# A change to a kernel

A Trainium2 kernel in Tile. Each change is traced through the code before it is run; then its result is given, and at the end why.

## The inputs

The reference program's inputs, by name, type and shape:

~~~text
x: float32 [32, 128, 128]
ctx_1024: float32 [32, 128, 128]
mask_BxS2_bf1: bool [32, 128]
mask_BxS_ik0: int32 [32, 128]
L0_xattn_Wq: float32 [128, 128]
L0_xattn_bq: float32 [128]
L0_xattn_Wk: float32 [128, 128]
L0_xattn_bk: float32 [128]
L0_xattn_Wv: float32 [128, 128]
L0_xattn_bv: float32 [128]
L0_xattn_Wo: float32 [128, 128]
L0_xattn_bo: float32 [128]
L0_ffn_w_gate: float32 [128, 8]
L0_ffn_w1: float32 [8, 128, 512]
L0_ffn_w2: float32 [8, 512, 128]
L1_xattn_Wq: float32 [128, 1024]
L1_xattn_Wkv: float32 [128, 2048]
L1_xattn_Wout: float32 [1024, 128]
L1_xattn_bout: float32 [128]
L1_ffn_w1: float32 [128, 512]
L1_ffn_b1: float32 [512]
L1_ffn_w2: float32 [512, 128]
L1_ffn_b2: float32 [128]
~~~

## The kernel

This version passes the check below. Parts that the changes do not touch are left out, as marked.

~~~python
import heapq
import math
from contextlib import ExitStack
from types import SimpleNamespace
import concourse.bass as bass
import concourse.tile as tile
from concourse import mybir
from concourse.masks import make_identity
from concourse._compat import with_exitstack
F16 = mybir.dt.float16
F32 = mybir.dt.float32
I32 = mybir.dt.int32
# ... lines 13 to 16 left out
PSUM = bass.MemoryType.PSUM
# ... lines 18 to 28 left out
):
# ... lines 30 to 33 left out
    H = 16
# ... lines 35 to 40 left out
    TS = 256
    TJ = TS // 128
# ... lines 43 to 47 left out
    const = ctx.enter_context(tc.tile_pool(name="const", bufs=1))
# ... lines 49 to 51 left out
    pools = {}
    def open_psum(stack, **banks):
        for k, n in banks.items():
            pools[k] = stack.enter_context(tc.tile_pool(name=f"ps_{k}", bufs=n, space=PSUM))
    def bank(kind, shape, name, dt=F32):
        return pools[kind].tile(shape, dt, tag=kind, name=name)
    xs = const.tile([128, NT, 128], F32, name="xs")
    xf = x.rearrange("b s d -> (b s) d").rearrange("(t p) d -> p t d", p=128)
    of = out.rearrange("b s d -> (b s) d").rearrange("(t p) d -> p t d", p=128)
    def load_x(g):
        nc.sync.dma_start(xs[:, 4 * g : 4 * g + 4, :], xf[:, 4 * g : 4 * g + 4, :])
    ident = const.tile([128, 128], F32, name="ident")
    make_identity(nc, ident)
    identh = const.tile([128, 128], F16, name="identh")
    nc.vector.tensor_copy(identh, ident)
    ones2 = const.tile([2, 512], F16, name="ones2")
    nc.gpsimd.memset(ones2, 1.0)
    mhalf = const.tile([128, 4], F32, name="mhalf")
# ... lines 70 to 75 stand in the diff
        n = 1
        for d in shape[1:]:
            n *= d
        if len(shape) == 3:
            hif, lof = hi.rearrange("p a b -> p (a b)"), lo.rearrange("p a b -> p (a b)")
        else:
            hif, lof = hi, lo
        w = min(n, 512)
        for i, c in enumerate(range(0, n, w)):
            st = {}
# ... lines 86 to 88 left out
            def high(c=c, st=st):
                nc.scalar.activation(hif[:, c : c + w], st["w"], AF.Copy, scale=WS)
            def low(c=c, st=st):
                nc.vector.scalar_tensor_tensor(
                    lof[:, c : c + w], st["w"], WS, hif[:, c : c + w], ALU.mult, ALU.subtract
                )
            flow.chain(
                pos + step * i, (SP, DMA, load), (ACT, acost(w) + 0.04, high), (DVE, vcost(w), low),
                gives=[gives], bank="stage",
            )
        return hi, lo
    def load_bias_rows(flow, pos, pool, stage, src, n, name, scale, gives):
        rows = pool.tile([2, n], F16, name=f"{name}_rows")
        st = {}
# ... lines 103 to 105 left out
        def high():
            nc.scalar.activation(rows[0:1, :], st["b"], AF.Copy, scale=scale)
        def low():
            st["l"] = stage.tile([1, n], F16, tag=f"blo{n}", name=f"blo_{name}", bufs=1)
            nc.vector.scalar_tensor_tensor(st["l"], st["b"], scale, rows[0:1, :], ALU.mult, ALU.subtract)
        def place():
            nc.sync.dma_start(rows[1:2, :], st["l"])
        flow.chain(pos, (SP, DMA, load), (ACT, 0.2, high), (DVE, 0.2, low), (SP, DMA, place), gives=[gives], bank="bias")
        return rows
    def mm3(o, a, b, first=True, last=True):
        ah, al = a
        bh, bl = b
        nc.tensor.matmul(o, ah, bl, start=first, stop=False)
        nc.tensor.matmul(o, ah, bh, start=False, stop=False)
        nc.tensor.matmul(o, al, bh, start=False, stop=last)
    def split(hi, lo, src, scale=1.0):
        nc.scalar.activation(hi, src, AF.Copy, scale=scale)
        if scale == 1.0:
            nc.vector.tensor_tensor(lo, src, hi, ALU.subtract)
        else:
            nc.vector.scalar_tensor_tensor(lo, src, scale, hi, ALU.mult, ALU.subtract)
    def layer_norm(t0, n, name, st, on_act, need):
# ... lines 128 to 132 left out
        def aggr(j):
            def f():
                if j == 0:
                    st["mv"] = pools["ln"].tile([128, n, 2], F32, tag=f"mv{n}{name}", name=f"mv_{name}_{t0}")
                nc.vector.bn_aggr(st["mv"][:, j, :], st.pop("b6"))
            return f
        def var():
            rstd = pools["ln"].tile([128, n], F32, tag=f"rstd{n}{name}", name=f"rs_{name}_{t0}")
# ... lines 141 to 144 left out
        def shift():
            nb = pools["ln"].tile([128, n], F32, tag=f"nb{n}{name}", name=f"nb_{name}_{t0}")
            nc.vector.scalar_tensor_tensor(nb, st["mv"][:, :, 0], -1.0, st["rstd"], ALU.mult, ALU.mult)
            st["nb"] = nb
        def norm(j):
            def f():
                if j == 0:
                    st["xn"] = pools["ln"].tile([128, max(n, 2), 128], F32, tag=f"xn{max(n, 2)}{name}", name=f"xn_{name}_{t0}")[:, :n, :]
                xn, src = st["xn"][:, j, :], xs[:, t0 + j, :]
                if on_act:
                    nc.scalar.activation(
                        xn, src, AF.Identity, bias=st["nb"][:, j : j + 1], scale=st["rstd"][:, j : j + 1]
                    )
                else:
                    nc.gpsimd.tensor_scalar(
                        xn, src, st["mv"][:, j, 0:1], st["rstd"][:, j : j + 1], ALU.subtract, ALU.mult
# ... lines 161 to 165 left out
        ops += [(DVE, 0.07, var), (POOL, 0.96 if n == 4 else 0.63, root)]
        if on_act:
            return ops + [(DVE, 0.07, shift)] + [(ACT, 0.39, norm(j)) for j in range(n)]
        return ops + [(POOL, 0.98, norm(j)) for j in range(n)]
    def flip(t0, n, name, st):
        def turn():
            p = bank("mm", [128, 512], f"lnps_{name}_{t0}")
            for j in range(n):
                nc.tensor.transpose(p[:, 128 * j : 128 * j + 128], st["xn"][:, j, :], ident)
            st["tp"] = p
        def hi():
            h = pools["ln"].tile([128, 128 * max(n, 2)], F16, tag=f"xnh{max(n, 2)}", name=f"xnh_{name}_{t0}")[:, : 128 * n]
            nc.scalar.copy(h, st["tp"][:, : 128 * n])
            st["xh"] = h
        def lo():
            l = pools["ln"].tile([128, 128 * max(n, 2)], F16, tag=f"xnl{max(n, 2)}", name=f"xnl_{name}_{t0}")[:, : 128 * n]
# ... lines 182 to 197 stand in the diff
            self.ops, self.free, self.when, self.left, self.n = [], {}, {}, {}, 0
        def chain(self, pos, *ops, needs=(), gives=(), bank=None):
            prev = None
            for i, (eng, cost, fn, *more) in enumerate(ops):
                last = i == len(ops) - 1
                cost, lag = cost if isinstance(cost, tuple) else (cost, 0.0)
                o = SimpleNamespace(
                    pos=pos + 1e-3 * i, seq=self.n, eng=eng, cost=cost, lag=lag, fn=fn, prev=prev, start=None,
                    needs=list(more[0]) if more else [], gives=list(more[1]) if len(more) > 1 else [],
                    take=bank if i == 0 else None, drop=bank if last else None,
                )
                self.n += 1
                if i == 0:
                    o.needs += list(needs)
                if last:
                    o.gives += list(gives)
                for k in o.gives:
                    self.left[k] = self.left.get(k, 0) + 1
                self.ops.append(o)
                prev = o
        def run(self, window, cold=0.0):
            todo = sorted(self.ops, key=lambda o: (o.pos, o.seq))
            self.ops, front = [], 0
            ready = {e: [] for e in (PE, ACT, DVE, POOL, SP)}
            after, wait = {}, {}
            def arm(o, t, src):
                o.at = max(o.at, t + (0.12 if src == o.eng else 0.2))
                o.deps -= 1
                if o.deps == 0:
                    ready[o.eng].append(o)
                    heapq.heappush(events, o.at)
            events = [0.0] + list(self.free.values())
            for o in todo:
                o.at, o.deps = 0.0, 1
                if o.prev is not None and o.prev.start is None:
                    o.deps += 1
                    after.setdefault(o.prev.seq, []).append(o)
                elif o.prev is not None:
                    o.at = max(o.at, o.prev.start + o.prev.cost + o.prev.lag)
                for k in o.needs:
# ... lines 238 to 240 left out
                    else:
                        o.at = max(o.at, self.when[k] + 0.2)
# ... lines 243 to 246 left out
            while len(placed) < len(todo):
                if not events:
                    stuck = [o for o in todo if o.start is None and o.deps == 0][:8] or [o for o in todo if o.start is None][:8]
                    raise RuntimeError(f"stuck: {[(o.pos, o.eng, o.fn.__qualname__, o.needs) for o in stuck]}")
                t = heapq.heappop(events)
                for d in [d for d in drops if d[0] <= t]:
                    drops.remove(d)
                    self.room[d[1]] += 1
                while front < len(todo) and todo[front].start is not None:
                    front += 1
                limit = todo[front].pos + window if front < len(todo) else 0.0
                for e, queue in ready.items():
                    if self.free.get(e, 0.0) > t:
                        continue
                    best = None
                    for o in queue:
                        if o.at <= t and o.pos <= limit and (o.take is None or self.room[o.take] > 0):
                            if best is None or (o.pos, o.seq) < (best.pos, best.seq):
                                best = o
                    if best is None:
                        continue
                    o = best
                    queue.remove(o)
                    o.start = t
                    if e == PE and t < cold:
                        o.cost *= 2
                    placed.append(o)
                    if o.take is not None:
                        self.room[o.take] -= 1
                    self.free[e] = t + o.cost
                    end = t + o.cost + o.lag
                    heapq.heappush(events, self.free[e])
                    heapq.heappush(events, t)
                    if o.drop is not None:
# ... lines 281 to 290 left out
            for end, kind in drops:
                self.room[kind] += 1
            for o in sorted(placed, key=lambda o: (o.start, o.seq)):
                o.fn()
# ... lines 295 to 311 left out
    def route_init():
        def offsets():
            nc.gpsimd.iota(iot, [[-1, E]], base=E, channel_multiplier=0, allow_small_or_imprecise_dtypes=True)
            nc.gpsimd.iota(eoff, [[REG, E]], base=0, channel_multiplier=0, allow_small_or_imprecise_dtypes=True)
            nc.gpsimd.tensor_copy(bcur, eoff)
        def ranks():
            nc.gpsimd.memset(ltri, 1.0)
            nc.gpsimd.affine_select(
                out=ltri, in_=ltri, pattern=[[1, 128]], compare_op=ALU.is_gt, fill=0.0, base=0, channel_multiplier=-1
# ... lines 321 to 338 left out
    def route(flow, pos, t0, n):
        st = {}
# ... lines 341 to 354 left out
        def top(k):
# ... lines 356 to 362 left out
            def first():
# ... lines 364 to 453 left out
    open_psum(psa, mm=3, sq=2, st=2, av=1)
    flow = Flow(mm=3, sq=2, st=2, av=1, stage=3, bias=1)
    with ExitStack() as c0:
        wp = c0.enter_context(tc.tile_pool(name="w0", bufs=1))
        pools["ln"] = c0.enter_context(tc.tile_pool(name="ln0", bufs=2))
        sp = c0.enter_context(tc.tile_pool(name="s0", bufs=2))
        pp = c0.enter_context(tc.tile_pool(name="p0", bufs=4))
# ... lines 461 to 630 left out
        def maxes(flow, pos, g):
# ... lines 632 to 653 left out
            def turn():
                st["psm"] = bank("mm", [32, 512], f"psm_{g}", F16)
                for j in range(4):
                    nc.tensor.transpose(
                        st["psm"][:, 128 * j : 128 * j + 128], st["mab"][:, j, :, :].rearrange("q h a -> q (h a)"), identh
                    )
# ... lines 660 to 681 left out
        def attend(flow, pos, g):
            state = {}
# ... lines 684 to 697 left out
            def values(j, p):
                def f():
# ... lines 700 to 702 left out
                    av = state["av"]
# ... lines 704 to 710 left out
            def keep(j):
                def f():
                    ot = sp.tile([128, 4, 128], F32, tag="ot", name=f"ot_{g}_{j}")
# ... lines 714 to 716 left out
            def turn1(j):
                def f():
                    ot = state.pop(("ot", j))
                    pst = bank("mm", [128, 4, 4, 32], f"pst_{g}_{j}")
# ... lines 721 to 730 left out
            def scale(j):
                def f():
                    on = sp.tile([128, 4, 4, 8], F32, tag="on", name=f"on_{g}_{j}")
# ... lines 734 to 739 left out
            def turn2(j):
                def f():
                    on = state.pop(("on", j))
                    pst = bank("mm", [128, 512], f"pst_{g}_{j}")
# ... lines 744 to 746 left out
            def o_hi(j):
                def f():
                    state[("oh", j)] = sp.tile([128, 128], F16, tag="oh", name=f"oh_{g}_{j}")
                    nc.scalar.copy(state[("oh", j)], state[("t", j)][:, :128])
                return f
            def o_lo(j):
                def f():
                    state[("ol", j)] = sp.tile([128, 128], F16, tag="ol", name=f"ol_{g}_{j}")
                    nc.vector.tensor_tensor(state[("ol", j)], state.pop(("t", j))[:, :128], state[("oh", j)], ALU.subtract)
                return f
            def o_proj(j):
                def f():
                    pso = bank("mm", [128, 512], f"pso_{g}_{j}")
# ... lines 760 to 763 left out
            def resid(j):
                def f():
                    xt = xs[:, 4 * g + j, :]
# ... lines 767 to 794 left out
        def wprep(e, half):
# ... lines 796 to 800 left out
            def high():
                st["wt"] = stage.tile([128, 2, 512], F16, tag="wt", name=f"wt_{e}_{half}", bufs=2)
                nc.scalar.activation(st["wt"][:, 0, :], st["w"], AF.Copy, scale=WS)
            def low():
# ... lines 805 to 835 left out
        first, second, spare = route_init()
        flow.chain(-2, first, second, spare, gives=["rinit"])
        flow.chain(40, (POOL, 1.0, map_init), gives=["minit"])
        for g in range(G):
            base = 16.0 * g
# ... lines 841 to 849 left out
            for half in range(2):
                load, high, low, store = wprep(g, half)
# ... lines 852 to 862 left out
        tiles = tl([128, E], F32, "tiles")
# ... lines 864 to 898 left out
        flow.chain(pos, (DVE, 0.07, ends), needs=[("cnt", NT), "rinit"], gives=["endi"])
# ... lines 900 to 920 left out
    def expert_tiles(flow, pos, mo, wrow, rowi):
        st = {}
        wbuf = [mo.tile([128, 4, 512], F16, name=f"wbuf_{i}", bufs=1) for i in range(NBW)]
        def xload(t):
            def f():
                v = nc.sync.value_load(rowi[0:1, t : t + 1], min_val=0, max_val=NROW - TS)
                xt = mo.tile([128, TJ, 128], F32, tag="xt", name=f"xt_{t}", bufs=4)
# ... lines 928 to 935 left out
        def turn(t):
            def mm():
                xt = st.pop(("x", t))
                p = bank("mm", [128, 512], f"psxt_{t}")
                for j in range(TJ):
                    nc.tensor.transpose(p[:, 128 * j : 128 * j + 128], xt[:, j, :], ident)
                st[("p", t)] = p
            def high():
                hi = mo.tile([128, TS], F16, tag="xth", name=f"xth_{t}", bufs=3)
                nc.scalar.copy(hi, st[("p", t)][:, :TS])
                st[("hi", t)] = hi
            def low():
                lo = mo.tile([128, TS], F16, tag="xtl", name=f"xtl_{t}", bufs=3)
                hi = st.pop(("hi", t))
                nc.vector.tensor_tensor(lo, st.pop(("p", t))[:, :TS], hi, ALU.subtract)
                st[("t", t)] = (hi, lo)
            return mm, high, low
        def hidden(t, half):
            fs = slice(2 * half, 2 * half + 2)
            def mm():
                wb = wbuf[t % NBW]
                if half == 0:
                    st[("h", t)] = (
                        mo.tile([128, 4, TS], F16, tag="hh", name=f"hh_{t}"),
                        mo.tile([128, 4, TS], F16, tag="hl", name=f"hl_{t}"),
                    )
                psh = bank("st", [128, 2, TS], f"psh_{t}_{half}")
                for i in range(2):
                    c = slice(128 * (2 * half + i), 128 * (2 * half + i) + 128)
                    mm3(psh[:, i, :], (wb[:, 0, c], wb[:, 1, c]), st[("t", t)])
                st[("ps", t, half)] = psh
            def high():
                nc.scalar.activation(st[("h", t)][0][:, fs, :], st[("ps", t, half)], AF.Relu)
            def low():
                hh, hl = st[("h", t)]
                nc.vector.scalar_tensor_tensor(
                    hl[:, fs, :], st.pop(("ps", t, half)), 0.0, hh[:, fs, :], ALU.max, ALU.subtract
                )
            return mm, high, low
        def outp(t, j):
            def f():
# ... lines 977 to 981 left out
                tok = slice(128 * j, 128 * j + 128)
                for f_ in range(4):
                    c = slice(128 * f_, 128 * f_ + 128)
                    mm3(psy[:, j, :], (hh[:, f_, tok], hl[:, f_, tok]), (wb[:, 2, c], wb[:, 3, c]), first=f_ == 0, last=f_ == 3)
            return f
        def result(t):
            st[("yo", t)] = mo.tile([128, TJ, 128], F32, tag="y", name=f"y_{t}", bufs=3)
            nc.scalar.activation(st[("yo", t)], st.pop(("y", t))[:, :TJ, :], AF.Copy, scale=IWS * IWS)
        def store(t):
            nc.sync.dma_start(yd[TS * t : TS * t + TS, :].rearrange("(a p) d -> p a d", p=128), st.pop(("yo", t)))
        for t in range(NTILE):
            b = pos + t
            flow.chain(
                b - 3.0, (SP, (0.85, 2.0), xload(t)), needs=["xd", "map"] + ([("xt2", t - 3)] if t >= 3 else []),
                gives=[("xl", t)],
            )
            flow.chain(
                b - 2.5, (SP, (0.85, 3.5), wload(t)), needs=["wd", "map"] + ([("yo", t - NBW)] if t >= NBW else []),
                gives=[("wl", t)],
            )
            m, h, l = turn(t)
            flow.chain(
                b - 1.2, (PE, 0.22, m), (ACT, acost(TS), h), (DVE, vcost(TS), l),
                needs=[("xl", t)] + ([("hid", t - 2)] if t >= 2 else []), gives=[("xt2", t)], bank="mm",
            )
            for half in range(2):
                m, h, l = hidden(t, half)
                flow.chain(
                    b + 0.3 * half, (PE, mcost(6, TS), m, [], [("hid", t)]), (ACT, acost(512), h), (DVE, vcost(512), l),
                    needs=[("xt2", t), ("wl", t)] + ([("yo", t - 2)] if t >= 2 else []), gives=[("hh", t)], bank="st",
                )
            flow.chain(
                b + 1.05, (PE, mcost(12, 128), outp(t, 0)), (PE, mcost(12, 128), outp(t, 1), [], [("yo", t)]),
                (ACT, acost(256), lambda t=t: result(t)), needs=[("hh", t)], gives=[("yr", t)], bank="sq",
            )
            flow.chain(b + 1.4, (SP, DMA, lambda t=t: store(t)), needs=[("yr", t)], gives=["yd"])
# ... lines 1018 to 1024 stand in the diff
        xp = c0.enter_context(tc.tile_pool(name="x1", bufs=2))
        vp = c0.enter_context(tc.tile_pool(name="v1", bufs=1))
        c1 = c0.enter_context(ExitStack())
        pools["ln"] = c1.enter_context(tc.tile_pool(name="lnr", bufs=2))
        mo = c1.enter_context(tc.tile_pool(name="mo", bufs=2))
        stage = c1.enter_context(tc.tile_pool(name="stage1", bufs=2))
        for i in range(2):
            route(flow, MB - 20 + 3 * i, NT - 4 + 2 * i, 2)
        wrow, rowi = tile_map(flow, MB - 10)
        flow.room["stage"] = 2
# ... lines 1035 to 1038 left out
        L1["o"] = load_split(flow, MB + 13, wp, stage, wout1, [128, 8, 128], "wout1", "wo1", step=1.0)
        L1["w1"] = load_split(flow, MB + 16, wp, stage, w1f, [128, 512], "w1f", "wf")
        L1["w2"] = load_split(flow, MB + 17, wp, stage, w2f, [128, 4, 128], "w2f", "wf")
        L1["bo"] = load_bias_rows(flow, MB + 18, wp, stage, bout1, 128, "bout1", WS, "wo1")
        L1["b2"] = load_bias_rows(flow, MB + 19, wp, stage, b2f, 128, "b2f", WS * WS, "wf")
        L1["b1"] = wp.tile([128, 4], F32, name="b1c")
        flow.chain(
            MB + 20, (SP, DMA, lambda: nc.sync.dma_start(L1["b1"], b1f)),
# ... lines 1047 to 1050 left out
        hot = wp.tile([65, H, 128], F16, name="hot1")
        negk = wp.tile([65, 128], F16, name="negk")
        mrow = [wp.tile([65, HT], F16, name=f"mrow1_{i}") for i in range(2)]
        vaug = [
            (vp.tile([128, H, 65], F16, name=f"vh1_{i}"), vp.tile([128, H, 64], F16, name=f"vl1_{i}")) for i in range(NV)
# ... lines 1056 to 1059 left out
        hotf = wp.tile([65, H], F32, name="hotf1")
        def setup_rows():
            nc.gpsimd.memset(hotf, 0.0)
            for b in (0, 32):
                nc.gpsimd.affine_select(
                    out=hotf, in_=hotf, pattern=[[-1, H]], compare_op=ALU.not_equal,
                    fill=-1.0, base=-b, channel_multiplier=1,
# ... lines 1067 to 1071 left out
        def setup_hot():
            nc.vector.tensor_copy(hot, hotf.unsqueeze(2).to_broadcast([65, H, 128]))
        flow.chain(MB - 7, (POOL, 1.5, setup_v), gives=["vone"])
        flow.chain(MB + 3, (POOL, 1.5, setup_rows), (DVE, 1.2, setup_hot), gives=["rows1"])
        kq, cxs = {}, {}
        def ctx_units(h):
# ... lines 1078 to 1084 left out
            def high():
# ... lines 1086 to 1088 left out
            def low():
# ... lines 1090 to 1096 left out
        def k_units(h):
            st = {}
            def unit(cp):
                c2 = slice(2 * cp, 2 * cp + 2)
                def mm():
                    if cp == 0:
                        kq[("k", h)] = kvp.tile([128, 2, 8, HT], F16, tag="k2", name=f"k2_{h}", bufs=NK)
                    if ("kl", cp // 2) not in st:
                        st[("kl", cp // 2)] = xp.tile([128, 4, HT], F16, tag="klt", name=f"klt_{h}_{cp}")
                    p = bank("mm", [128, 2, HT], f"psk1_{h}_{cp}")
                    for i in range(2):
                        mm3(p[:, i, :], col(Wk, 2 * cp + i), cxs[h])
                    st[cp] = p
                def high():
                    nc.scalar.activation(kq[("k", h)][:, 0, c2, :], st[cp], AF.Copy, scale=IWS)
                def low():
# ... lines 1113 to 1118 left out
            def stack(half):
                cc = slice(4 * half, 4 * half + 4)
# ... lines 1121 to 1129 left out
        def q_units(h, st):
            def unit(cp):
                a = 2 * (cp % 2)
                def mm():
                    if cp == 0:
                        kq[("q", h)] = pools["q"].tile([128, 2, 8, HT], F16, tag="q2", name=f"q2_{h}")
                        kq[("ql", h)] = pools["q"].tile([128, 8, HT], F16, tag="ql", name=f"ql1_{h}")
                    if ("n", cp // 2) not in st:
                        st[("n", cp // 2)] = xp.tile([128, 4, HT], F16, tag="qn", name=f"qn_{h}_{cp}")
                    p = bank("mm", [128, 2, HT], f"psq1_{h}_{cp}")
                    for i in range(2):
                        mm3(p[:, i, :], col(L1["q"], 2 * cp + i), st["xt"])
                    st[cp] = p
                def high():
                    qn = st[("n", cp // 2)]
                    nc.scalar.activation(qn[:, a : a + 2, :], st[cp], AF.Copy, scale=IWS * 0.125)
                def low():
# ... lines 1147 to 1161 left out
        def combine(t):
# ... lines 1163 to 1172 left out
            def add(k):
                def f():
                    xt = xs[:, t, :]
# ... lines 1176 to 1178 left out
        def maxes(h, parts):
            st = {}
            def unit(j, p):
                par = p % 2
                def mm():
                    if not st:
                        st["m"] = xp.tile([128, 2, H], F32, tag="m", name=f"m1_{h}")
                    k2, q2 = kq[("k", h)], kq[("q", h)]
                    tok = slice(128 * j, 128 * j + 128)
                    sq = bank("sq", [128, 4, 128], f"sq1_{h}_{j}_{p}")
                    for r in range(4):
                        c = 4 * (p // 2) + r
                        nc.tensor.matmul(sq[:, r, :], q2[:, par, c, tok], k2[:, par, c, tok], start=True, stop=True)
                    st[(j, p)] = sq
# ... lines 1193 to 1197 left out
            def rows(j0, n):
# ... lines 1199 to 1202 left out
                def turn():
                    psm = bank("mm", [16, 512], f"psm1_{h}_{j0}")
                    for j in range(n):
                        nc.tensor.transpose(psm[:, 128 * j : 128 * j + 128], st["m"][:, j0 + j, :], ident)
                    st["ps"] = psm
                def high():
                    nc.scalar.copy(mrow[h % 2][0:16, tok], st["ps"][:, : 128 * n])
                def low():
                    mr = mrow[h % 2]
                    nc.vector.tensor_tensor(mr[32:48, tok], st.pop("ps")[:, : 128 * n], mr[0:16, tok], ALU.subtract)
                return less, turn, high, low
            return {(j, p): unit(j, p) for j in range(2) for p in range(4)}, [rows(j0, n) for j0, n in parts]
        def v_unit(t, c):
            st = {}
            def mm():
                p = bank("mm", [128, 512], f"psv1_{t}_{c}")
                mm3(p, col(cxs[t // 2], t % 2), col(Wv, c, 512))
                st["p"] = p.rearrange("p (h d) -> p h d", d=64)
            def high():
                nc.scalar.activation(vaug[t % NV][0][:, 8 * c : 8 * c + 8, 0:64], st["p"], AF.Copy, scale=IWS)
            def low():
                vh, vl = vaug[t % NV]
                nc.vector.scalar_tensor_tensor(
                    vl[:, 8 * c : 8 * c + 8, :], st.pop("p"), IWS, vh[:, 8 * c : 8 * c + 8, 0:64], ALU.mult, ALU.subtract
                )
            return mm, high, low
        state = {}
        def scores(t, p):
            h, j = t // 2, t % 2
            st = {}
            def mm():
                mr = mrow[h % 2]
                k2, q2, ql = kq[("k", h)], kq[("q", h)], kq[("ql", h)]
                tok = slice(128 * j, 128 * j + 128)
                par = p % 2
                rows = slice(64 * par, 64 * par + 64)
                s = bank("st", [128, 4, 128], f"st1_{t}_{p}")
                for i in range(4):
                    c = 4 * (p // 2) + i
                    hd = 2 * c + par
                    o = s[:, i, :]
                    nc.tensor.matmul(o, k2[rows, par, c, tok], ql[rows, c, tok], start=True, stop=False)
                    nc.tensor.matmul(o, k2[:, par, c, tok], q2[:, par, c, tok], start=False, stop=False)
                    nc.tensor.matmul(o, negk[64:65, :], mr[64:65, tok], start=False, stop=False)
                    nc.tensor.matmul(o, hot[:, hd, :], mr[:, tok], start=False, stop=True)
                st["s"] = s
            def high():
                st["h"] = pp.tile([128, 4, 128], F16, tag="ph", name=f"ph1_{t}_{p}")
                nc.scalar.activation(st["h"], st["s"], AF.Exp)
            def full():
# ... lines 1253 to 1259 stand in the diff
        def values(t, p):
# ... lines 1261 to 1268 stand in the diff
                for i in range(4):
                    hd = 2 * (4 * (p // 2) + i) + par
                    nc.tensor.matmul(av[:, i, :], ph[:, i, :], vh[:, hd, :], start=True, stop=False)
                    nc.tensor.matmul(av[:, i, 0:64], ph[:, i, :], vl[:, hd, :], start=False, stop=False)
                    nc.tensor.matmul(av[:, i, :], pl[:, i, :], vh[:, hd, :], start=False, stop=True)
                st["av"] = av
            def recip():
                st["rd"] = sp.tile([128, 4], F32, tag="rd", name=f"rd1_{t}_{p}")
# ... lines 1277 to 1318 stand in the diff
            def resid():
                xt = xs[:, t, :]
                nc.vector.scalar_tensor_tensor(xt, st.pop("p")[:, :128], IWS, xt, ALU.mult, ALU.add)
            return [mm(0), mm(1)], resid
        def ffn(t0, n):
# ... lines 1324 to 1330 stand in the diff
                    if fp == 0:
                        st["h"] = (
                            sp.tile([128, 4, HT], F16, tag="fh", name=f"fh_{t0}", bufs=1)[:, :, :w],
                            sp.tile([128, 4, HT], F16, tag="fl", name=f"fl_{t0}", bufs=1)[:, :, :w],
                        )
                    psh = bank("mm", [128, 2, w], f"psf_{t0}_{fp}")
                    for i in range(2):
                        mm3(psh[:, i, :], col(L1["w1"], 2 * fp + i), st["xt"])
                    st[("p", fp)] = psh
                def high():
                    for i in range(2):
                        f = 2 * fp + i
                        nc.scalar.activation(
                            st["h"][0][:, f, :], st[("p", fp)][:, i, :], AF.Relu, bias=L1["b1"][:, f : f + 1]
                        )
                def full():
                    st[("f", fp)] = sp.tile([128, 2, HT], F32, tag="ff", name=f"ff_{t0}_{fp}")[:, :, :w]
                    for i in range(2):
                        f = 2 * fp + i
                        nc.vector.tensor_scalar(
                            st[("f", fp)][:, i, :], st[("p", fp)][:, i, :], L1["b1"][:, f : f + 1], 0.0, ALU.add, ALU.max
                        )
                def low():
                    hh, hl = st["h"]
                    nc.gpsimd.tensor_tensor(hl[:, fs, :], st.pop(("f", fp)), hh[:, fs, :], ALU.subtract)
                return mm, high, full, low
            def u_y(j):
                def f():
# ... lines 1359 to 1363 left out
                    for k in range(4):
                        a = (hh[:, k, 128 * j : 128 * j + 128], hl[:, k, 128 * j : 128 * j + 128])
                        mm3(o, a, (w2[0][:, k, :], w2[1][:, k, :]), first=k == 0, last=False)
                    nc.tensor.matmul(o, ones2[:, :128], L1["b2"], start=False, stop=True)
                return f
            def total():
                st["yo"] = sp.tile([128, 2, 128], F32, tag="yo", name=f"yo_{t0}", bufs=1)[:, :n, :]
# ... lines 1371 to 1375 left out
            return norm, flips, [u_h(0), u_h(1)], [u_y(j) for j in range(n)], total, store
        def lay(pos, unit, costs, **kw):
            flow.chain(pos, *[(e, c, f) for (e, c), f in zip(costs, unit)], **kw)
        PROJ = ((PE, mcost(6, 256)), (ACT, acost(512)), (DVE, vcost(512)))
        def past(key, i, d):
            return [(key, i - d)] if i >= d else []
        def ctx_work(h, pos):
            load, high, low, _, _ = ctx_units(h)
# ... lines 1384 to 1389 left out
            for cp, unit in enumerate(units):
                m, hi, lo = unit
# ... lines 1392 to 1396 left out
            for half, (odd, cross, even) in enumerate(stacks):
                flow.chain(
                    pos + 2 * half + 1.5, (SP, DMA, odd), needs=[("ku", h, half)], gives=[("kodd", h, half), ("k2", h)]
                )
                flow.chain(pos + 2 * half + 1.5, (SP, DMA, cross), needs=[("ku", h, half)], gives=[("kst", 2 * h + half), ("k2", h)])
                flow.chain(
                    pos + 2 * half + 1.6, (SP, DMA, even), needs=[("kodd", h, half)], gives=[("kst", 2 * h + half), ("k2", h)]
                )
        def v_work(t, pos):
            for c in range(2):
                m, hi, lo = v_unit(t, c)
                flow.chain(
                    pos + c, (PE, mcost(3, 512), m, [], [("vp1", t // 2)]), (ACT, acost(512), hi), (DVE, vcost(512), lo),
                    needs=[("cx1", t // 2), "wv1", "vone"] + past("val1", t, NV), gives=[("v1", t)], bank="mm",
# ... lines 1411 to 1416 left out
        with tc.manual_schedule():
            flow.run(400)
        c1.close()
        psa.close()
        open_psum(c0, mm=4, sq=1, st=2, av=1)
        flow.room.update(mm=4, sq=1, st=2, av=1)
        pools["ln"] = c0.enter_context(tc.tile_pool(name="ln1", bufs=2))
        pools["q"] = c0.enter_context(tc.tile_pool(name="q1", bufs=3))
        sp = c0.enter_context(tc.tile_pool(name="s1", bufs=2))
        pp = c0.enter_context(tc.tile_pool(name="p1", bufs=4))
        for h in range(HG):
            base = LB + 8.0 * h
            if h >= NK:
                ctx_work(h, base - 17.4)
            _, _, _, load_mask, masks = ctx_units(h)
            flow.chain(base - 8, (SP, DMA, load_mask), (DVE, 0.2, masks), needs=["rows1"] + past("sc1", h, 2), gives=[("mask", h)])
            for i in range(2):
                t = 2 * h + i
                gathers, adds = combine(t)
                for k in range(2):
                    n = 2 * t + k
                    flow.chain(
                        base - 26 + n - 4 * h, (POOL, (1.04, 1.6), gathers[k]), needs=["yd", "ypos"] + past("ya", n, 4),
                        gives=[("yg", n)],
                    )
                    flow.chain(
                        base - 22 + n - 4 * h, (DVE, 0.27, adds[k]), needs=[("yg", n), "gate"] + ([("ya", n - 1)] if k else []),
                        gives=[("ya", n), ("x2", t)],
                    )
            st = {}
# ... lines 1447 to 1453 stand in the diff
                flow.chain(
                    base - 13.9 + cp, (PE, mcost(6, 256), m, [], [("qp", h)]), (ACT, acost(512), hi, [], [("qh", h, cp // 2)]),
                    (DVE, vcost(512), lo), needs=[("xt1", h), "wq1"] + past("sc1", h, 3) + past("qst", 2 * h + cp // 2, 2),
                    gives=[("ql1", h), ("qst", 2 * h + cp // 2)], bank="mm",
                )
            for half in range(2):
                flow.chain(
                    base - 12.4 + 2 * half, *[(SP, (0.63, 2.0 if i == 3 else 0.0), f) for i, f in enumerate(stacks[half])],
                    needs=[("qh", h, half)], gives=[("q2", h), ("qst", 2 * h + half)],
# ... lines 1463 to 1468 left out
            for i, (j, p) in enumerate(order):
                lay(
                    base - 8.9 + i, units[(j, p)], ((PE, mcost(4, 128)), (DVE, vcost(512))), needs=[("k2", h), ("q2", h)],
                    gives=[("m1", h, j if h == 0 else 0)], bank="sq",
                )
            for i, (less, turn, high, low) in enumerate(rows):
                w = 128 * (3 - len(rows))
                flow.chain(base - 1.4, (DVE, 0.1, less), needs=[("m1", h, i)], gives=[("ml", h, i)])
                lay(
                    base - 1.3, (turn, high, low), ((PE, 0.1 * (3 - len(rows))), (ACT, acost(w)), (DVE, vcost(w))),
                    needs=[("ml", h, i), "rows1"] + past("sc1", h, 2), gives=[("mr", h, i)], bank="mm",
                )
            for i in range(2):
                t = 2 * h + i
                b = base + 4 * i
                if t >= NV:
                    v_work(t, b - 3.5)
                for p in range(4):
                    n = 4 * t + p
                    m, high, full, low = scores(t, p)
                    flow.chain(
                        b + p, (PE, mcost(16, 128), m, [], [("sc1", h)]), (ACT, acost(512), high, past("va1", n, 4)),
                        (ACT, acost(512), full, past("pl", n, 3), [("s1", n)]), bank="st",
                        needs=[("mr", h, i if h == 0 else 0), ("mask", h), ("ql1", h), ("k2", h), ("q2", h)],
                    )
                    flow.chain(b + p + 0.2, (POOL, 1.11, low), needs=[("s1", n)], gives=[("pl", n)])
# ... lines 1495 to 1519 stand in the diff
                        e + 4 + 0.5 * fp, (PE, mcost(6, w), m), (ACT, 2 * acost(w) + 0.2, high), (DVE, 2 * vcost(w), full),
                        needs=[("xtf", t0), "wf"] + (past("fy", h, 1) if n == 2 else [("fy", h - 1)]),
                        gives=[("ff", t0, fp)], bank="mm",
                    )
                    flow.chain(e + 4.6 + 0.5 * fp, (POOL, 0.05 + 0.00207 * 2 * w, low), needs=[("ff", t0, fp)], gives=[("fh", t0)])
                flow.chain(
                    e + 6, *[(PE, mcost(13, 128), y, [], [("fy", h)]) for y in ys], (DVE, vcost(w), total),
                    needs=[("fh", t0)], gives=[("fo", t0)], bank="mm",
                )
                flow.chain(e + 6.5, (SP, DMA, store), needs=[("fo", t0)], gives=["out"])
        with tc.manual_schedule():
            flow.run(100)
_OUTS = [((32, 128, 128), "float32")]
# ... lines 1533 to 1580 left out
~~~

## The check

Each version is built for the chip and then run in the instruction-level simulator with its race detector on. The run must end, and the outputs must be finite and agree with the reference within bounds. A version can fail by a data race, a semaphore race, a deadlock, NaN or inf, wrong values, a read of memory that it has not written, or a refusal by the build. The simulator fills memory that was never written with NaN and refuses most reads of bytes that still belong to an earlier tile. Tile gives a tile its slot at its first write; tiles of one tag take their slots in the order in which the code first writes them, while other ready work may be reordered; a deadlock over slots is found when the kernel is built. The race detector takes semaphore waits and drains, with what follows from them, as order. Queue order serves between TensorE's matmuls and transposes, except in the row-tile case below; on another engine it does not order a compute instruction's write after an earlier compute instruction's read, whatever the distance. It also counts as data races, when nothing orders them, two engines on one PSUM bank and 32-partition quadrant, reads included; two matmuls from different row tiles of one tiling mode into one bank and quadrant; and two Pool instructions in which different Q7 cores both read or both write the same 16 partitions, the cores being counted from each operand's start partition. A wait on an engine's compute instruction covers its earlier compute instructions. Most reads of SBUF or PSUM bytes last written under another tensor's name are refused, padding included.

## Change 1, to the kernel above

~~~diff
--- before.py
+++ after.py
@@ -70,6 +70,15 @@
     nc.gpsimd.memset(mhalf, -0.5)
     warm = const.tile([128, 1], F32, name="warm")
     nc.scalar.activation(warm, mhalf[:, 0:1], AF.Exp)
+    PE, ACT, DVE, POOL, SP = "PE", "ACT", "DVE", "POOL", "SP"
+    DMA = (0.63, 2.0)
+    TDMA = (0.63, 2.6)
+    def acost(n):
+        return 0.05 + 0.00084 * n
+    def vcost(n):
+        return 0.06 + 0.00106 * n
+    def mcost(n, cols):
+        return n * (0.003 + cols / 2400.0)
     def load_split(flow, pos, pool, stage, src, shape, name, gives, bufs=2, step=0.0):
         hi = pool.tile(shape, F16, name=f"{name}_hi")
         lo = pool.tile(shape, F16, name=f"{name}_lo")
@@ -182,16 +191,21 @@
             nc.vector.tensor_tensor(l, st["tp"][:, : 128 * n], st["xh"], ALU.subtract)
             st["xt"] = (st["xh"], l)
         return (PE, 0.107 * n, turn), (ACT, acost(128 * n), hi), (DVE, vcost(128 * n), lo)
+    LOW = {"DVE": (DVE, vcost, "vector"), "POOL": (POOL, lambda n: 0.05 + 0.00207 * n, "gpsimd")}
+    def flip_dma(t0, n, name, st, low_on):
+        eng, cost, queue = LOW[low_on]
+        def hi():
+            st["xc"] = pools["ln"].tile([128, 4, 128], F16, tag="xc", name=f"xc_{name}_{t0}")[:, : 2 * n, :]
+            nc.scalar.copy(st["xc"][:, :n, :], st["xn"])
+        def lo():
+            getattr(nc, queue).tensor_tensor(st["xc"][:, n:, :], st["xn"], st["xc"][:, :n, :], ALU.subtract)
+        def turn():
+            t = pools["ln"].tile([128, 4, 128], F16, tag="xct", name=f"xct_{name}_{t0}")[:, : 2 * n, :]
+            nc.sync.dma_start_transpose(t, st["xc"].rearrange("p a d -> p (a d)"))
+            st["xt"] = (t[:, :n, :].rearrange("p a t -> p (a t)"), t[:, n:, :].rearrange("p a t -> p (a t)"))
+        return (ACT, acost(128 * n) + 0.04, hi), (eng, cost(128 * n), lo), (SP, TDMA, turn)
     def col(p, j, w=128):
         return p[0][:, w * j : w * j + w], p[1][:, w * j : w * j + w]
-    PE, ACT, DVE, POOL, SP = "PE", "ACT", "DVE", "POOL", "SP"
-    DMA = (0.63, 2.0)
-    def acost(n):
-        return 0.05 + 0.00084 * n
-    def vcost(n):
-        return 0.06 + 0.00106 * n
-    def mcost(n, cols):
-        return n * (0.003 + cols / 2400.0)
     class Flow:
         def __init__(self, **room):
             self.room = room
@@ -1018,7 +1032,9 @@
     HG = 2 * G
     HT = 256
     MB, LB = 200.0, 400.0
-    L1_ACT, FFN_ACT = False, False
+    L1_ACT, FFN_ACT = True, True
+    O_LOW, X_LOW = "POOL", "POOL"
+    FIN = 8.0
     with ExitStack() as c0:
         wp = c0.enter_context(tc.tile_pool(name="w1", bufs=1))
         kvp = c0.enter_context(tc.tile_pool(name="kv1", bufs=3))
@@ -1253,7 +1269,7 @@
                 st["f"] = pp.tile([128, 4, 128], F32, tag="pf", name=f"pf1_{t}_{p}", bufs=3)
                 nc.scalar.activation(st["f"], st.pop("s"), AF.Exp)
             def low():
-                pl = pp.tile([128, 4, 128], F16, tag="pl", name=f"pl1_{t}_{p}")
+                pl = pp.tile([128, 4, 128], F16, tag="pl", name=f"pl1_{t}_{p}", bufs=3)
                 nc.gpsimd.tensor_tensor(pl, st.pop("f"), st["h"], ALU.subtract)
                 state[("p", t, p)] = (st.pop("h"), pl)
             return mm, high, full, low
@@ -1261,8 +1277,8 @@
             par = p % 2
             st = {}
             def mm():
-                if p == 0:
-                    state[("on", t)] = sp.tile([128, H, 64], F32, tag="on", name=f"on1_{t}")
+                if p % 2 == 0:
+                    state[("on", t, p // 2)] = sp.tile([128, 8, 64], F32, tag="on", name=f"on1_{t}_{p}")
                 vh, vl = vaug[t % NV]
                 ph, pl = state.pop(("p", t, p))
                 av = bank("av", [128, 4, 65], f"av1_{t}_{p}")
@@ -1277,42 +1293,37 @@
                 nc.vector.reciprocal(st["rd"], st["av"][:, :, 64])
             def scale():
                 nc.vector.tensor_tensor(
-                    state[("on", t)][:, 8 * (p // 2) + par : 8 * (p // 2) + 8 : 2, :], st.pop("av")[:, :, 0:64],
+                    state[("on", t, p // 2)][:, par:8:2, :], st.pop("av")[:, :, 0:64],
                     st.pop("rd").unsqueeze(2).to_broadcast([128, 4, 64]), ALU.mult,
                 )
             return mm, recip, scale
         def turn_o(t, c):
             st = {}
-            c4 = slice(4 * c, 4 * c + 4)
-            def mm():
-                onf = state[("on", t)].rearrange("p h d -> p (h d)")
-                if c == 0:
-                    state[("o", t)] = (
-                        sp.tile([128, 8, 128], F16, tag="oh", name=f"o1h_{t}"),
-                        sp.tile([128, 8, 128], F16, tag="ol", name=f"o1l_{t}"),
-                    )
-                pst = bank("mm", [128, 4, 128], f"pst1_{t}_{c}")
-                for i in range(4):
-                    cc = 4 * c + i
-                    nc.tensor.transpose(pst[:, i, :], onf[:, 128 * cc : 128 * cc + 128], ident)
-                st["p"] = pst
+            eng, cost, queue = LOW[O_LOW]
             def high():
-                nc.scalar.copy(state[("o", t)][0][:, c4, :], st["p"])
+                st["c"] = sp.tile([128, 2, 512], F16, tag="oc", name=f"oc1_{t}_{c}")
+                nc.scalar.copy(st["c"][:, 0, :], state[("on", t, c)].rearrange("p h d -> p (h d)"))
             def low():
-                oh, ol = state[("o", t)]
-                nc.vector.tensor_tensor(ol[:, c4, :], st.pop("p"), oh[:, c4, :], ALU.subtract)
-            return mm, high, low
+                on = state[("on", t, c)].rearrange("p h d -> p (h d)")
+                getattr(nc, queue).tensor_tensor(st["c"][:, 1, :], on, st["c"][:, 0, :], ALU.subtract)
+            def turn():
+                ot = sp.tile([128, 2, 4, 128], F16, tag="ot1", name=f"ot1_{t}_{c}", bufs=4)
+                nc.sync.dma_start_transpose(
+                    ot.rearrange("p a c q -> p (a c) q"), st["c"].rearrange("p a d -> p (a d)")
+                )
+                state[("o", t, c)] = ot
+            return (ACT, acost(512) + 0.04, high), (eng, cost(512), low), (SP, TDMA, turn)
         def finish(t):
             st = {}
             def mm(c):
                 def f():
-                    oh, ol = state[("o", t)]
+                    ot = state.pop(("o", t, c))
                     wo = L1["o"]
                     if c == 0:
                         st["p"] = bank("mm", [128, 512], f"pso1_{t}")
                     pso = st["p"][:, :128]
                     for k in range(4 * c, 4 * c + 4):
-                        mm3(pso, (oh[:, k, :], ol[:, k, :]), (wo[0][:, k, :], wo[1][:, k, :]), first=k == 0, last=False)
+                        mm3(pso, (ot[:, 0, k - 4 * c, :], ot[:, 1, k - 4 * c, :]), (wo[0][:, k, :], wo[1][:, k, :]), first=k == 0, last=False)
                     if c == 1:
                         nc.tensor.matmul(pso, ones2[:, :128], L1["bo"], start=False, stop=True)
                 return f
@@ -1324,7 +1335,7 @@
             st = {}
             w = 128 * n
             norm = layer_norm(t0, n, "ffn", st, FFN_ACT, "x3")
-            flips = flip(t0, n, "ffn", st)
+            flips = flip_dma(t0, n, "ffn", st, X_LOW)
             def u_h(fp):
                 fs = slice(2 * fp, 2 * fp + 2)
                 def mm():
@@ -1447,7 +1458,7 @@
             flow.chain(
                 base - 19.4, *layer_norm(2 * h, 2, "l1", st, h < 3 or L1_ACT, "x2"), needs=past("xt1", h, 2), gives=[("xn1", h)]
             )
-            flow.chain(base - 15.4, *flip(2 * h, 2, "l1", st), needs=[("xn1", h)] + past("qp", h, 2), gives=[("xt1", h)], bank="mm")
+            flow.chain(base - 15.4, *flip_dma(2 * h, 2, "l1", st, X_LOW), needs=[("xn1", h)] + past("qp", h, 2), gives=[("xt1", h)])
             units, stacks = q_units(h, st)
             for cp, unit in enumerate(units):
                 m, hi, lo = unit
@@ -1495,25 +1506,27 @@
                     m, recip, scale = values(t, p)
                     flow.chain(
                         b + p + 1.5, (PE, mcost(12, 65), m, [], [("va1", n), ("val1", t)]), (DVE, 0.1, recip), (DVE, 0.34, scale),
-                        needs=[("pl", n), ("v1", t)] + past("to", t, 2), gives=[("on1", t, p // 2)], bank="av",
+                        needs=[("pl", n), ("v1", t)] + past("to", 2 * t + p // 2, 2), gives=[("on1", t, p // 2)], bank="av",
                     )
                 for c in range(2):
-                    m, high, low = turn_o(t, c)
+                    n = 2 * t + c
+                    high, low, turn = turn_o(t, c)
+                    (eng, cost, fn) = low
                     flow.chain(
-                        b + 3.2 + 2 * c, (PE, 0.43, m, [], [("to", t)]), (ACT, acost(512), high), (DVE, vcost(512), low),
-                        needs=[("on1", t, c)] + past("fin", t, 2), gives=[("o1", t, c)], bank="mm",
+                        b + 3.2 + 2 * c, high, (eng, cost, fn, [], [("to", n)]), turn,
+                        needs=[("on1", t, c)] + past("o1", n, 2) + past("fin", n, 4), gives=[("o1", n)],
                     )
                 mms, resid = finish(t)
                 flow.chain(
-                    b + 6.2, (PE, mcost(12, 128), mms[0], [("o1", t, 0)]), (PE, mcost(13, 128), mms[1], [], [("fin", t)]),
-                    (DVE, 0.2, resid), needs=[("o1", t, 1), "wo1"], gives=[("x3", t)], bank="mm",
+                    b + FIN, (PE, mcost(12, 128), mms[0], [("o1", 2 * t)], [("fin", 2 * t)]), (PE, mcost(13, 128), mms[1], [], [("fin", 2 * t + 1)]),
+                    (DVE, 0.2, resid), needs=[("o1", 2 * t + 1), "wo1"], gives=[("x3", t)], bank="mm",
                 )
             for t0, n in ((2 * h, 2),) if h < HG - 1 else ((2 * h, 1), (2 * h + 1, 1)):
                 norm, flips, hs, ys, total, store = ffn(t0, n)
                 e = base + (11 if n == 2 else 7 + 4 * (t0 % 2))
                 w = 128 * n
                 flow.chain(e, *norm, needs=[("xtf", t0 - (3 if t0 % 2 else 4))] if t0 >= 4 else [], gives=[("xnf", t0)])
-                flow.chain(e + 2.5, *flips, needs=[("xnf", t0)], gives=[("xtf", t0)], bank="mm")
+                flow.chain(e + 2.5, *flips, needs=[("xnf", t0)], gives=[("xtf", t0)])
                 for fp, unit in enumerate(hs):
                     m, high, full, low = unit
                     flow.chain(
~~~

### Trace

1. Hunks in order.
- `PE, ACT...`, `DMA`, `acost`, `vcost` and `mcost` move up; `TDMA` is new.
- `flip_dma` is added. It uses ln tags `xc` and `xct` (F16 [128,4,128], pool bufs 2) and a transposing DMA on SP.
- `L1_ACT, FFN_ACT` become True; `O_LOW`, `X_LOW` and `FIN` are new.
- Tag `pl` goes from pool bufs 4 to 3.
- Tag `on` becomes one [128,8,64] tile per half.
- `turn_o` loses its PE transpose and PSUM bank. Tags `oh`/`ol` are replaced by `oc` (bufs 2) and `ot1` (bufs 4).
- `finish` reads `ot`.
- ffn and l1 use `flip_dma` without bank "mm".
- The keys `to`, `o1` and `fin` are renumbered by n = 2t+c.

2. Are the moved names defined before use? `LOW` evaluates `DVE`, `vcost` and `POOL` after their new place. `load_split` and `flip` only use them when called. `LOW["POOL"]` gives ("POOL", lambda, "gpsimd"). `TDMA` is a tuple, and `chain` unpacks `cost if isinstance(cost, tuple)`. Closed.

3. `flip_dma` with n=2. `xc` is [128,4,128]: blocks 0,1 are written by ACT from `xn`, and blocks 2,3 by Pool as xn - hi. The source is flattened to [128,512]. The destination block a receives the transpose of columns 128a..128a+127, so `t[:, :2, :]` holds hi for tokens 0..255 and `t[:, 2:, :]` holds lo. Flattening "p a t" gives column 128j+token, the layout that the old `flip` produced. With n=1 the slice is `[:, :2, :]`, the source is [128,256], block 0 is hi and block 1 is lo. Every byte the DMA reads has been written.

4. Is the transposing DMA legal? The Trainium skill on DMA transpose asks for HWDGE, an SBUF destination, a 2-byte dtype, a partition count that is a multiple of 16 and 32-byte alignment. SP, SBUF, F16 and 128 partitions meet that; slices start at tile starts, which Tile pads. Could two transposing streams overlap? All printed transposing DMAs go through `nc.sync`, one stream, and Tile serializes such streams anyway. The gathers are issued from Pool; their lines are left out, and the graph calls them plain row gathers only by name.

5. Pool operands: `tensor_tensor` reads `xn` (F32 SBUF) and `xc` (F16 SBUF), and writes SBUF. In `turn_o` it reads `on` and `oc`, both in SBUF. No PSUM operand arises. All start at partition 0, so the Q7 cores line up.

6. `on` indices. Heads are hd = 2*(4*(p//2)+i)+par. For p=0 they are 0,2,4,6; for p=1 they are 1,3,5,7; for p=2 they are 8,10,12,14, local 0,2,4,6. `par:8:2` takes four local heads, matching [128,4,64]. The tile is made at p=0 and p=2, and `("on1", t, p // 2)` is given twice, so `turn_o` starts only after both scales. All 512 columns are written.

7. `turn_o` layout. `oc` flattens to a*512 + 128*c' + q, giving 8 blocks. `ot` viewed as (a c) has 8 blocks, with block 4a+c' at `ot[:, a, c', :]`. In `finish`, for c=1 and k=4..7, `ot[:, 0, k-4, :]` is chunk k-4 of half 1, which is global columns 128k. The old code used `onf[:, 128*cc...]`. They match, and `first=k == 0` still opens the PSUM group once. `wo` is still indexed by k.

8. Slot needs of `on`, `oc` and `ot1`. The `on` tile number n=2t+c reuses n-2; `past("to", 2*t + p // 2, 2)` waits for the low of n-2, the last reader (its high precedes it in the chain). At t=0 there is no wait. At t=1, p=0 it is ("to",0). At t=63, p=2 it is ("to",125). `oc` n waits on ("o1", n-2), given by the DMA. `ot1` n waits on ("fin", n-4), given by `mms[0]` or `mms[1]` of tile t-2. All three match their bufs. Can fin and turn_o wait on each other? finish(t-2) needs o1 2t-4 and 2t-3, which need fin of t-4; the chain goes backward only.

9. `finish`: the chain's needs give the first op `o1 2t+1` and its own list gives `o1 2t`. Both halves are ready before `mms[0]`. `state.pop(("o", t, c))` happens once per c.

10. `pl` with three bufs. Low n takes the slot of n-3, whose reader is the values matmul n-3. The low's only need is ("s1", n). Behind s1 stand `past("pl", n, 3)` and, through high, `past("va1", n, 4)`. So va1 n-3 is not stated as a need: a slot need is weaker by one than the buffer count. Does a race follow? No, Tile adds the wait on the release. Can a deadlock follow? It requires low n to be placed before values n-3, and that matmul, on some path, to stand behind a Pool op placed after low n.

11. Numbers for that. Low costs 1.11, so low n starts at least 2.22 after low n-3 ends. Values n-3 is ready 0.2 after that end, at pos b+p-1.5, below scores n at b+p, so PE prefers it. The longest competing PE op is 16*(0.003+0.0533)=0.90. The av chain itself takes 0.36+0.2+0.1+0.12+0.34, near 1.1. The usual slack is therefore positive. The Pool op that values 4t wants is to(2t-2), whose on tile completes at values 4t-3. Low 4t+3 cannot come before va1 4t-1 plus an ACT pair. The low of turn_o has pos b-0.8, ahead of those lows. Two further Pool lows per t also slow the pl stream. An inversion is possible but not shown by the printed lines.

12. Shared `xct` between l1 and ffn, bufs 2. The l1 flip needs `past("qp", h, 2)` and does not count ffn tiles. The old tags `xnh2`/`xnl2` were shared in the same way. New is that the writer is an SP DMA, so a late q reader would hold SP rather than ACT. In position order: ffn(h-4) at 8h-18.5, l1(h) at 8h-15.4, ffn(h-3) at 8h-10.5; q units of h run from 8h-13.9 to 8h-10.9, and u_h of ffn(h-4) ends near 8h-16.5. Readers two tiles back come first in nominal order. If the simulated order runs ahead, a stall is conceivable, so this stays a residual risk.

13. LN on ACT: FFN n=2 and n=1 use tags `nb2ffn` and `nb1ffn`, written by `shift` before `norm`. `mv[:, :, 0]` at n=1 is [128,1]. Identity with pointer bias and scale is already the path for h<3. The `xn` reuse needs (`xt1` h-2, `xtf`) now end at the DMA, after both of its readers.

14. PSUM: removing bank "mm" from the flips and `turn_o` matches the removed `bank("mm", ...)` calls. `finish` and the ffn units keep theirs.

15. Space per partition: on -4096, oh/ol -8192, oc +4096, ot1 +8192, pl -1024, xnh/xnl -2048, xc/xct +4096, nb about +128. The net is near +1.1 KiB. The total cannot be formed from the printed lines.

16. Weighing: values, indices, legality and the stated slot needs close. Two slot needs are loose (pl at n-3, shared xct), each able to give a build-time deadlock only on an unusual order. The riskiest new access is the Pool write to `pl` in three slots, held safe by Tile's release wait and by `past("va1", n, 4)` with the 2.2 slack. The forecast is a pass, with deadlock the chief alternative.

Verdict before the run: it passes the check (chance of passing: 64 in 100).

### Result

The version deadlocked.

~~~text
DeadlockException: Deadlock detected!
Tile xct_ffn_0_9978 (needed by I-9979, InstDmaTransposeAnt from kernel.py::204) is waiting for a slot of tag 'xct' of pool 'ln1' (bufs=2); all of that tag's slots are held by xct_l1_10_9904, xct_l1_8_9220.
If the tiles on a line above must be live at the same time, raise bufs= for their tag or give some of them another tag.
  line 1590, in kernel: with _tile.TileContext(nc, schedule_with_timeline_sim=True) as tc:
~~~

## Trying a fix

Step 12 found this: `xct_ffn_0_9978` waits while `xct_l1_10_9904` and `xct_l1_8_9220` hold both slots of `xct`. `past("qp", h, 2)` counts only l1 tiles. Each stream needs its own tags and matching needs, likewise for `xc`; step 10's loose `pl` need is tightened too.

~~~diff
--- before.py
+++ after.py
@@ -196,10 +196,10 @@
         eng, cost, queue = LOW[low_on]
         def hi():
-            st["xc"] = pools["ln"].tile([128, 4, 128], F16, tag="xc", name=f"xc_{name}_{t0}")[:, : 2 * n, :]
+            st["xc"] = pools["ln"].tile([128, 4, 128], F16, tag=f"xc{name}", name=f"xc_{name}_{t0}", bufs=1)[:, : 2 * n, :]
             nc.scalar.copy(st["xc"][:, :n, :], st["xn"])
         def lo():
             getattr(nc, queue).tensor_tensor(st["xc"][:, n:, :], st["xn"], st["xc"][:, :n, :], ALU.subtract)
         def turn():
-            t = pools["ln"].tile([128, 4, 128], F16, tag="xct", name=f"xct_{name}_{t0}")[:, : 2 * n, :]
+            t = pools["ln"].tile([128, 4, 128], F16, tag=f"xct{name}", name=f"xct_{name}_{t0}", bufs=1)[:, : 2 * n, :]
             nc.sync.dma_start_transpose(t, st["xc"].rearrange("p a d -> p (a d)"))
             st["xt"] = (t[:, :n, :].rearrange("p a t -> p (a t)"), t[:, n:, :].rearrange("p a t -> p (a t)"))
@@ -1459,5 +1459,5 @@
                 base - 19.4, *layer_norm(2 * h, 2, "l1", st, h < 3 or L1_ACT, "x2"), needs=past("xt1", h, 2), gives=[("xn1", h)]
             )
-            flow.chain(base - 15.4, *flip_dma(2 * h, 2, "l1", st, X_LOW), needs=[("xn1", h)] + past("qp", h, 2), gives=[("xt1", h)])
+            flow.chain(base - 15.4, *flip_dma(2 * h, 2, "l1", st, X_LOW), needs=[("xn1", h)] + past("qp", h, 1), gives=[("xt1", h)])
             units, stacks = q_units(h, st)
             for cp, unit in enumerate(units):
@@ -1503,5 +1503,5 @@
                         needs=[("mr", h, i if h == 0 else 0), ("mask", h), ("ql1", h), ("k2", h), ("q2", h)],
                     )
-                    flow.chain(b + p + 0.2, (POOL, 1.11, low), needs=[("s1", n)], gives=[("pl", n)])
+                    flow.chain(b + p + 0.2, (POOL, 1.11, low), needs=[("s1", n)] + past("va1", n, 3), gives=[("pl", n)])
                     m, recip, scale = values(t, p)
                     flow.chain(
@@ -1527,5 +1527,8 @@
                 w = 128 * n
                 flow.chain(e, *norm, needs=[("xtf", t0 - (3 if t0 % 2 else 4))] if t0 >= 4 else [], gives=[("xnf", t0)])
-                flow.chain(e + 2.5, *flips, needs=[("xnf", t0)], gives=[("xtf", t0)])
+                flow.chain(
+                    e + 2.5, *flips, gives=[("xtf", t0)],
+                    needs=[("xnf", t0)] + ([("ff", t0 - 2 + t0 % 2, fp) for fp in range(2)] if t0 >= 2 else []),
+                )
                 for fp, unit in enumerate(hs):
                     m, high, full, low = unit
~~~

With one slot per stream, `qp` of h-1 and both `ff` keys of the previous ffn tile put the last readers before the next flip, and those keys also follow the DMA that reads `xc`. All needs point backward. The four slots occupy the same space as before. The main risk is another slot inversion in a left-out unit, or a space or race fault that the deadlock hid. Chance of passing: 70 in 100.

The patched version passed the check.

The pass confirms that separate tags with covering needs remove this deadlock; the patched version was not run on a chip. The patch cures the fault. It gives up the second l1 slot's overlap, and `ff` waits for ACT and DVE beyond the PE readers. The added `pl` need was not tested alone. Step 12 had named only a risk in `xct`; it was the message that showed the deadlock. Own tags are one remedy, not the only one: the message also offers a larger `bufs`, which was not run. `fh`, `fl` and `yo` have `bufs=1`, yet the last ffn tile's chains state no need on the preceding tile's `ys` or store.

## Why change 1 failed

The rule comes from the message: a tile waits for a slot of its own tag, and all of them were held. Before the change no key held later l1 tiles behind an earlier ffn tile on the shared `xnh2` and `xnl2` either. With `L1_ACT` False, l1 norms from h=3 ran on Pool, and each flip took an "mm" bank. That this order kept the l1 tiles back is likely, not run.

On a chip. The build stops while the instructions are being ordered, so no program exists and nothing reaches a chip.

The trace in hindsight. Step 12 had the right tag and the missing count, but closed with "Readers two tiles back come first in nominal order" and "a stall is conceivable". It leaned on nominal position to predict placement. The printed `run` picks, for each engine, the lowest position among the ops that are ready within `window`, so a later position goes first when an earlier one is not ready. Also, `past("qp", h, 2)` by itself permits two live l1 tiles, which fill both slots.

Step 16 is wrong to say that the shared `xct` deadlocks "only on an unusual order", since the order that the kernel's own `run` produced was enough. It also ranked the Pool write to `pl` as the riskiest access, and the tile that stopped the build was `xct`.

Step 8 misstates the last trip. The output has 32·128/128 = 32 token tiles, so t ends at 31 and the last wait is ("to", 61), not ("to", 125) at t=63.

Steps 10 and 11 named a second loose count, `pl` at n-3. The patched version states it as `past("va1", n, 3)`.

To carry over. When two chains share a pool tag and their order comes from a cost-driven list scheduler, check that, before each write, the readers of the tile written `bufs` earlier on that tag can finish, whichever chain wrote it. Stated needs that cover those readers are one way to make sure; separate tags with their own needs are another. If one chain's own distance already equals `bufs`, the other chain can be left without a slot, whatever the nominal positions.
